# A change to a kernel

A Trainium2 kernel in raw Bass for eight cores. Each change is traced through the code before it is run; then its result is given, and at the end why.

## The inputs

The reference program's inputs, by name, type and shape, before any split over the cores:

~~~text
x: float32 [32, 256, 256]
ctx_1024: float32 [32, 256, 256]
itok_BxS2_4_31999: int32 [32, 256]
ctxb_2048x64: float32 [32, 256, 64]
L0_xattn_A: float32 [64, 64]
L0_xattn_Bmat: float32 [256, 64]
L0_xattn_Cmat: float32 [64, 256]
L0_xattn_W_in: float32 [256, 256]
L0_xattn_b_in: float32 [256]
L0_xattn_W_qkv: float32 [768, 256]
L0_xattn_b_qkv: float32 [768]
L0_xattn_W_o: float32 [256, 256]
L0_xattn_b_o: float32 [256]
L0_xattn_W_prog: float32 [256, 64]
L0_xattn_b_prog: float32 [256]
L0_xattn_g1: float32 [256]
L0_xattn_beta1: float32 [256]
L0_xattn_g2: float32 [256]
L0_xattn_beta2: float32 [256]
~~~

## The kernel

This version passes the check below. Parts that the changes do not touch are left out, as marked.

~~~python
from contextlib import ExitStack
import concourse.bass as bass
from concourse import mybir
F32 = mybir.dt.float32
F32R = mybir.dt.float32r
ALU = mybir.AluOpType
ACT = mybir.ActivationFunctionType
AX = mybir.AxisListType
P = 128
EPS = 1e-5
CORES = 8
def xattn_seq_kernel(nc, x, ctx_in, probs, A, Bmat, Cmat, W_in, b_in, W_qkv, b_qkv, W_o, b_o,
                     W_prog, b_prog, g1, beta1, g2, beta2, out):
    B, T, H = x.shape
    S = A.shape[0]
    PR = probs.shape[2]
    HD = 32
    NH = H // HD
    NG = H // P
    NJ = P // HD
    NC = T // P
    MR = 3 * HD
    SCALE = float(HD) ** -0.5
    TQ = P // B
    TO = P // B
    NK = T // TO
    HV = HD + 1
    NS = 3
    STACK = 16 * 3
    VECS, WEIGHTS, ROWS = 8, 6, 4
    assert TO == 32 and 2 * S == P
    stack = ExitStack()
    with stack:
        def sb(name, shape, dt=F32):
            return stack.enter_context(nc.sbuf_tensor(name, shape, dt))
        def sem(name):
            return stack.enter_context(nc.semaphore(name))
        def sems(name, n):
            return [sem(f"{name}{i}") for i in range(n)]
# ... lines 40 to 44 left out
        wkv_lo = sb("wkv_lo", [P, NG, 2 * H], F32R)
        woT = sb("woT", [P, NG, H])
        wu = sb("wu", [P, NG, S])
        aT2 = sb("aT2", [P, S])
        c2 = sb("c2", [P, H])
        vecs = sb("vecs", [P, 5, NG])
        bqk_perm = sb("bqk_perm", [P, 4])
# ... lines 52 to 60 left out
        prob_part = sb("prob_part", [P, PR])
        prob_meanT = sb("prob_meanT", [PR, B, TO])
        x_in = sb("x_in", [P, B, NC, H])
        c_in = sb("c_in", [P, B, NC, H])
# ... lines 65 to 76 left out
        neg_max = sb("neg_max", [P, NG, NC, MR + NH])
        first_probs = sb("first_probs", [P, 2 * NG, NJ, TO])
        probs_exp = [sb(f"probs_exp{i}", [P, 2 * NG, NJ, T]) for i in range(B)]
        resid = sb("resid", [P, NK, H])
        rinv = sb("rinv", [P, NH])
        o_sb = sb("o_sb", [P, NH, HD])
        oT_first = sb("oT_first", [P, NG, P])
        oT_pair = [sb(f"oT_pair{i}", [P, NG, 2, B, TO]) for i in range(2)]
        stat2 = sb("stat2", [P, 6])
        mv2 = sb("mv2", [P, 2])
# ... lines 87 to 89 left out
        xn2T = sb("xn2T", [P, NG, P])
        out_sb = sb("out_sb", [P, 2, H])
        yu = sb("yu", [P, NK, B, TO])
        def in_probs(i, rows, first, width):
            return probs_exp[i][0:rows].rearrange("p n j t -> p (n j t)")[:, first:first + width]
        wqkv_nat = in_probs(B - 1, P, 0, 6 * H).rearrange("p (r h) -> p r h", h=H)
        wT = in_probs(B - 1, P, 6 * H, NG * 3 * H).rearrange("p (k c) -> p k c", k=NG)
        prob_in = in_probs(B - 1, P, 12 * H, T // TQ * PR)
        wo_nat = in_probs(B - 2, P, 0, NG * H).rearrange("p (r h) -> p r h", h=H)
        win_nat = in_probs(B - 2, P, NG * H, NG * H).rearrange("p (r h) -> p r h", h=H)
        bmat = in_probs(B - 2, P, 2 * NG * H, NG * S).rearrange("p (r s) -> p r s", s=S)
        a_twice = in_probs(B - 2, S, 5 * H, P)
        wprog_nat = in_probs(B - 2, P, 6 * H, NG * PR).rearrange("p (r s) -> p r s", s=PR)
        wprogT = in_probs(B - 2, PR, 7 * H, H)
        wu_raw = in_probs(B - 2, P, 8 * H, NG * S).rearrange("p (k s) -> p k s", k=NG)
        unit = [stack.enter_context(nc.psum_tensor(f"unit{i}", [P, NJ, T], F32)) for i in range(NS)]
        bank = [stack.enter_context(nc.psum_tensor(f"bank{i}", [P, 2, T], F32)) for i in range(2)]
        flat0 = bank[0][:].rearrange("p a b -> p (a b)")
        values_v = flat0[:, 0:NH * HV].rearrange("p (h d) -> p h d", d=HV)
        pair_v = [values_v, unit[0][:, 2:4].rearrange("p a b -> p (a b)")[:, 0:NH * HV]
                  .rearrange("p (h d) -> p h d", d=HV)]
        u_bank = bank[1][S:P, 1, 0:P]
        turn_bank = bank[1][:, 0, :].rearrange("p (g t) -> p g t", g=NG)
        y_bank = [bank[1][:, 1, :]] + [unit[2][:, 2, :]] * (NK - 1)
        z_bank = unit[0][0:S, 0, 0:B]
        out_bank = [unit[1][:, 2 * i, :] for i in range(2)]
        first_maxT = flat0[:, NH * HV:NH * HV + P]
        first_bank = bank[1][:].rearrange("p a (m t) -> p (a m) t", t=TO)
        clock_bank = unit[2][0:S, 0:2].rearrange("p a b -> p (a b)")
        weights_in = sem("weights_in")
        wqkv_in = sem("wqkv_in")
        norm_in = sem("norm_in")
        vecs_in = sem("vecs_in")
        rows_in = sem("rows_in")
        resid_in = sem("resid_in")
        wkv_ready = sem("wkv_ready")
        wq_ready = sem("wq_ready")
        indicators = sem("indicators")
        bias_psum = sem("bias_psum")
        bias_ready = sem("bias_ready")
        consts_pool = sem("consts_pool")
        consts_dve = sem("consts_dve")
        weights_turned = sem("weights_turned")
        weights_taken = sem("weights_taken")
# ... lines 134 to 175 left out
        o_done = sem("o_done")
        oT_psum = sem("oT_psum")
        oT_done = sem("oT_done")
        y_psum = sem("y_psum")
        x1_done = sem("x1_done")
        dve_stat2 = sem("dve_stat2")
        dve_mv2 = sem("dve_mv2")
        stats2_done = sem("stats2_done")
        pool_pow2 = sem("pool_pow2")
        norm2_done = sem("norm2_done")
        base_done = sem("base_done")
        x2T_psum = sem("x2T_psum")
        x2T_done = sem("x2T_done")
        u_psum = sem("u_psum")
        u_done = sem("u_done")
        out_psum = sem("out_psum")
        out_done = sem("out_done")
        stored = sems("stored", 2)
        z_ready = sem("z_ready")
        y_ready = sem("y_ready")
        def wait(eng, s, value):
            if value > 0:
                eng.wait_ge(s, value)
        uses = []
        for s in range(B):
            uses += [("maxima", s - 1, 1)] if 0 < s < B - 1 else []
            uses += [("scores", s, 0), ("scores", s, 1)]
            uses += [("logits", s - 1, 2), ("logits", s - 1, 3)] if s else []
            uses += [("maxima", s, 0)] if s < B - 1 else []
            uses += [("scores", s, 2), ("scores", s, 3)]
            uses += [("logits", s, 0), ("logits", s, 1)]
        uses += [("logits", B - 1, 2), ("logits", B - 1, 3)]
        def unit_of(what, b, n):
            if what == "maxima" and b == B - 1:
                what, n = "scores", 2 + n
            elif (what, b, n) == ("maxima", B - 2, 1):
                return bank[1]
            return unit[uses.index((what, b, n)) % NS]
        def score_block(b, n):
            return divmod(n, 2) if b < B - 1 else (n % 2, n // 2)
        def x_bank(b):
            return bank[b % 2][:] if b else unit[1][:, 0:2]
        def maxima_spread(b, g):
            return (q_stack[b % NS][MR:MR + NH, :, g],
                    unit_of("maxima", b, g)[MR:MR + NH, 0:1, :].broadcast_to([NH, NJ, T]))
        def first_spread(b, g):
            return (q_stack[b % NS][MR:MR + NH, :, g, 0:TO],
                    first_maxT[MR:MR + NH, 0:TO].unsqueeze(1).broadcast_to([NH, NJ, TO]))
        last_parts = [(slice(0, H // 2), out_bank[(NK - 1) % 2][:, 0:H // 2]), (slice(H // 2, H), turn_bank[:, 0])]
        block = stack.enter_context(nc.Block())
        @block.sync
        def _(sp):
            sp.dma_start(wqkv_nat, W_qkv.rearrange("(r p) h -> p r h", p=P)).then_inc(wqkv_in, 16)
            for n, v in enumerate((g1, beta1)):
                sp.dma_start(vecs[:, n, :], v.rearrange("(g p) -> p g", p=P), allow_slow_non_contiguous=True)\
                    .then_inc(norm_in, 16)
            def load_xc(b):
                sp.dma_start(x_in[:, b], x[b].rearrange("(c p) h -> p c h", p=P)).then_inc(xc_in[b], 16)
                sp.dma_start(c_in[:, b], ctx_in[b].rearrange("(c p) h -> p c h", p=P)).then_inc(xc_in[b], 16)
            def load_small(loads, done):
                for dst, src in loads:
                    sp.dma_start(dst, src, allow_slow_non_contiguous=True).then_inc(done, 16)
            load_xc(1)
            bqk_by_head = b_qkv[0:2 * H].rearrange("(g j d) -> j d g", j=NJ, d=HD)
            vec_loads = [(vecs[:, 2 + n, :], v.rearrange("(g p) -> p g", p=P)) for n, v in enumerate((g2, beta2, b_in))]
            vec_loads += [(bqk_perm[j:P:NJ, :], bqk_by_head[j]) for j in range(NJ)]
            vec_loads += [(bv_nat[:], b_qkv[2 * H:3 * H].rearrange("(g p) -> p g", p=P))]
# ... lines 243 to 256 left out
            row_loads = [
                (bo_row[:], b_o.rearrange("(a h) -> a h", a=1).broadcast_to([P, H])),
                (bprog_row[:], b_prog.rearrange("(a h) -> a h", a=1).broadcast_to([P, H])),
                (c2[0:S, :], Cmat), (c2[S:P, :], Cmat),
            ]
            assert len(row_loads) == ROWS
            def stack_part(b, dst, src, rows, done):
                for r in rows:
                    sp.dma_start(dst[b % NS][HD * r:HD * r + HD].bitcast(F32).rearrange("p j g t -> p j (g t)"),
                                 src[b % 2][:].bitcast(F32).rearrange("p g t -> p (g t)")).then_inc(done[b], 16)
            for b in range(B):
                wait(sp, logit_psum, 4 * (b - NS + 1))
                sp.wait_ge(k_high, b + 1)
                stack_part(b, k_stack, k_hi, (0, 1), k_stacked)
# ... lines 271 to 278 left out
                if b == 1:
                    for i in range(B):
                        sp.dma_start(resid[TO * i:TO * i + TO], x[i].rearrange("(k t) h -> t k h", t=TO))\
                            .then_inc(resid_in, 16)
            for k in range(NK):
                sp.wait_ge(out_done, k + 1 + (k == NK - 1))
                sp.dma_start(out[:, TO * k:TO * k + TO], out_sb[:, k % 2]).then_inc(stored[k % 2], 16)
            for n in range(2):
                sp.wait_ge(stored[n], 16 * (NK // 2))
        @block.gpsimd
        def _(pool):
            pool.memset(ident[:], 0.0).then_inc(consts_pool, 1)
            pool.memset(sel_batch[:], 1.0 / T).then_inc(consts_pool, 1)
            pool.wait_ge(consts_pool, 2)
            pool.affine_select(out=ident[:], in_=ident[:], compare_op=ALU.not_equal, fill=1.0, base=0,
                               pattern=[[-1, P]], channel_multiplier=1).then_inc(consts_pool, 1)
            pool.affine_select(out=sel_batch[:], in_=sel_batch[:], compare_op=ALU.is_ge, fill=0.0, base=0,
                               pattern=[[-TQ, B]], channel_multiplier=1).then_inc(consts_pool, 1)
            pool.wait_ge(consts_pool, 4)
            pool.affine_select(out=sel_batch[:], in_=sel_batch[:], compare_op=ALU.is_ge, fill=0.0, base=TQ - 1,
                               pattern=[[TQ, B]], channel_multiplier=-1).then_inc(consts_pool, 1)
            pool.memset(neg_max[:], 0.0).then_inc(consts_pool, 1)
            pool.wait_ge(consts_pool, 6)
            pool.wait_ge(consts_dve, 1)
            def deviations(b, first=0, last=4):
                pool.wait_ge(stats1_done[b], 1 + (first == 0 and last == 2))
                pool.tensor_tensor(rstd1[:, b, first:last], rstd1[:, b, first:last], minus_half[:, first:last], ALU.pow)\
                    .then_inc(pool_pow1[b], 1)
            def normalise(b, with_c):
                pool.wait_ge(pool_pow1[b], 1 + (b == 0))
                for n, (src, done) in enumerate(((x_in, x_normed), (c_in, c_normed))[0:1 + with_c]):
                    for c in range(NC):
                        m = 2 * n + c
                        last = pool.tensor_scalar(src[:, b, c], src[:, b, c],
                                                  nmean1[:, b, m:m + 1], rstd1[:, b, m:m + 1], ALU.add, ALU.mult)
                    last.then_inc(done[b], 1)
            deviations(0, 2, 4)
            deviations(0, 0, 2)
            normalise(0, False)
            deviations(1)
            normalise(1, False)
            deviations(2)
            normalise(2, True)
            deviations(3)
            normalise(3, True)
            pool.wait_ge(sums_done, 3)
            pool.wait_ge(resid_in, 16 * B)
            pool.tensor_tensor(resid[:], resid[:], bo[:].unsqueeze(1).broadcast_to([P, NK, H]), ALU.add)\
                .then_inc(resid_pre, 1)
            for k in range(NK):
                pool.wait_ge(stats2_done, k + 1)
                pool.tensor_tensor(rstd2[:], rstd2[:], minus_half[:, 0:1], ALU.pow).then_inc(pool_pow2, 1)
                pool.wait_ge(norm2_done, k + 1)
                pool.tensor_tensor(resid[:, k], resid[:, k], mod[:], ALU.add).then_inc(base_done, 1)
        @block.scalar
        def _(act):
# ... lines 335 to 339 left out
            def indicator(n):
                act.activation(k_stack[n][MR:MR + NH], ident[MR:MR + NH, MR:MR + NH]
                               .rearrange("p (g j) -> p j g", j=NJ).unsqueeze(3).broadcast_to([NH, NJ, NG, T]),
                               ACT.Identity).then_inc(indicators, 1)
# ... lines 344 to 357 left out
            def rows_transposed(b):
                act.wait_ge(cT_psum, b + 1)
                wait(act, v_psum, b)
                act.activation(cnT_hi[:], bank[1 - b % 2][:], ACT.Identity).then_inc(cT_done, 1)
                act.wait_ge(xT_psum, b + 1)
                wait(act, q_psum, b)
                act.activation(xnT[:], x_bank(b), ACT.Identity).then_inc(xT_done, 1)
            def keys(b):
                act.wait_ge(k_psum, b + 1)
                act.wait_ge(bias_ready, 1)
                if b >= 2:
                    act.wait_ge(k_stacked[b - 2], STACK)
                for g in range(NG):
                    last = act.activation(k_hi[b % 2][:, g], bank[b % 2][:, g], ACT.Identity, bias=bqk[:, 2 + g:3 + g])
                last.then_inc(k_high, 1)
            def queries(b):
                act.wait_ge(q_psum, b + 1)
                act.wait_ge(bias_ready, 2)
                if b >= 2:
                    act.wait_ge(q_stacked[b - 2], STACK)
                for g in range(NG):
                    last = act.activation(q_hi[b % 2][:, g], bank[1 - b % 2][:, g], ACT.Identity, bias=bqk[:, g:g + 1])
                last.then_inc(q_high, 1)
            def keep_values(b):
                act.wait_ge(v_psum, b + 1)
                act.wait_ge(consts_dve, 3)
                for c in range(NC):
                    last = act.activation(v_aug[:, b, c, :, 0:HD],
                                          bank[b % 2][:, c].rearrange("p (h d) -> p h d", d=HD), ACT.Identity)
                last.then_inc(v_done, 1)
            def spread_maxima(b, g):
                act.wait_ge(maxT_psum, 2 * b + g + 1)
                act.activation(*maxima_spread(b, g), ACT.Identity).then_inc(maxT_done[g], 1)
            def exponentials(b, n):
                if b >= B - 2:
                    act.wait_ge(sums_done, 3)
                act.wait_ge(logit_psum, 4 * b + n + 1)
                act.activation(probs_exp[b][:, n], unit_of("logits", b, n)[:], ACT.Exp, scale=SCALE).then_inc(exp_done, 1)
            def setup_copies(n):
                act.wait_ge(weights_turned, 4 + n)
                if n == 0:
                    for r in range(NG):
                        last = act.activation(woT[:, :, P * r:P * r + P],
                                              unit[0][:, r].rearrange("p (k c) -> p k c", k=NG), ACT.Identity)
                else:
                    for k in range(NG):
                        act.activation(bv[:, k:k + 1], unit[1][:, 1, P + k:P + k + 1], ACT.Identity, bias=bv_nat[:, k:k + 1])
                    act.activation(wprogT, unit[1][0:PR, 0, :], ACT.Identity)
                    act.activation(aT2[:], unit[1][:, 1, 0:S], ACT.Identity)
                    act.activation(prob_meanT[:], unit[1][0:PR, 3, 0:B].unsqueeze(2).broadcast_to([PR, B, TO]), ACT.Identity)
                    nat = unit[1][:, 2, 0:NG * S].rearrange("p (k s) -> p k s", k=NG)
                    for k in range(NG):
                        act.activation(wu[:, k], nat[:, k], ACT.Identity, scale=vecs[:, 2, k:k + 1])
# ... lines 411 to 418 left out
            for s in range(-1, B):
# ... lines 420 to 441 left out
                if s + 2 < B:
                    rows_transposed(s + 2)
                if s == -1:
                    setup_copies(1)
                if s == B - 1:
                    act.wait_ge(first_logits, 2 * NG)
                    act.activation(first_probs[:], first_bank.rearrange("p (n j) t -> p n j t", j=NJ), ACT.Exp, scale=SCALE)\
                        .then_inc(first_exp, 1)
                    spread_maxima(s, 0)
                    act.wait_ge(oT_psum, 1)
                    act.activation(oT_first[:], turn_bank, ACT.Identity).then_inc(oT_done, 1)
                if s >= 0:
                    exponentials(s, 0)
                    exponentials(s, 1)
            exponentials(B - 1, 2)
            exponentials(B - 1, 3)
            for t in range(1, T):
                act.wait_ge(z_ready, t)
                act.activation(yu[0:S, t // TO, :, t % TO], z_bank, ACT.Silu).then_inc(y_ready, 1)
        @block.vector
        def _(dve):
            dve.memset(minus_half[:], -0.5).then_inc(consts_dve, 1)
            dve.memset(table_seed[:], 0.0).then_inc(consts_dve, 1)
            dve.memset(v_aug[:, :, :, :, HD:HV], 1.0).then_inc(consts_dve, 1)
            dve.memset(yu[0:S, 0, :, 0:1], 0.0).then_inc(y_ready, 1)
            def statistics(b, first=0, last=4):
                for m in range(first, last):
                    ins = dve.bn_stats(stat1[:, b, m], (x_in, c_in)[m // NC][:, b, m % NC])
                ins.then_inc(dve_stat1[b], 1)
                dve.wait_ge(dve_stat1[b], 1 + (first == 0 and last == 2))
                for m in range(first, last):
                    ins = dve.bn_aggr(mv1[:, b, m], stat1[:, b, m])
                ins.then_inc(dve_mv1[b], 1)
                dve.wait_ge(dve_mv1[b], 1 + (first == 0 and last == 2))
                dve.tensor_scalar(nmean1[:, b, first:last], mv1[:, b, first:last, 0], -1.0, None, ALU.mult)
                dve.tensor_scalar(rstd1[:, b, first:last], mv1[:, b, first:last, 1], EPS, None, ALU.add)\
                    .then_inc(stats1_done[b], 1)
            def normalise_c(b):
                dve.wait_ge(pool_pow1[b], 1)
                for c in range(NC):
                    m = 2 + c
                    last = dve.tensor_scalar(c_in[:, b, c], c_in[:, b, c],
                                             nmean1[:, b, m:m + 1], rstd1[:, b, m:m + 1], ALU.add, ALU.mult)
                last.then_inc(c_normed[b], 1)
            def context_low(b):
                dve.wait_ge(cT_done, b + 1)
                dve.tensor_tensor(cnT_lo[:], bank[1 - b % 2][:], cnT_hi[:].bitcast(F32), ALU.subtract).then_inc(c_split, 1)
            def keys_low(b):
                if b >= 2:
                    dve.wait_ge(k_stacked[b - 2], STACK)
                dve.wait_ge(k_high, b + 1)
                for g in range(NG):
                    last = dve.scalar_tensor_tensor(k_lo[b % 2][:, g], bank[b % 2][:, g], bqk[:, 2 + g:3 + g],
                                                    k_hi[b % 2][:, g].bitcast(F32), ALU.add, ALU.subtract)
                last.then_inc(k_split, 1)
            def queries_low(b):
                if b >= 2:
                    dve.wait_ge(q_stacked[b - 2], STACK)
                dve.wait_ge(q_high, b + 1)
                for g in range(NG):
                    last = dve.scalar_tensor_tensor(q_lo[b % 2][:, g], bank[1 - b % 2][:, g], bqk[:, g:g + 1],
                                                    q_hi[b % 2][:, g].bitcast(F32), ALU.add, ALU.subtract)
                last.then_inc(q_split, 1)
            dve.wait_ge(c0_in, 16)
# ... lines 506 to 519 left out
            dve.wait_ge(bias_psum, 1)
            dve.tensor_tensor(bqk[:, 2:4], unit[0][:, 0, 2:4], bqk_perm[:, 2:4], ALU.add).then_inc(bias_ready, 1)
            context_low(0)
            dve.wait_ge(xc_in[1], 32)
            statistics(1)
            dve.wait_ge(bias_psum, 2)
            dve.tensor_tensor(bqk[:, 0:2], unit[0][:, 0, 0:2], bqk_perm[:, 0:2], ALU.add).then_inc(bias_ready, 1)
            keys_low(0)
            queries_low(0)
            normalise_c(1)
            dve.wait_ge(weights_in, 16 * WEIGHTS)
            dve.tensor_reduce(prob_part[:], prob_in.rearrange("p (t s) -> p s t", s=PR), AX.X, ALU.add)\
                .then_inc(consts_dve, 1)
            dve.wait_ge(xc_in[2], 32)
# ... lines 534 to 538 left out
            def divide_first():
                dve.wait_ge(o_psum, 1)
                dve.reciprocal(rinv[:], values_v[:, :, HD]).then_inc(dve_rinv, 1)
                dve.wait_ge(dve_rinv, 1)
                dve.tensor_tensor(o_sb[:], values_v[:, :, 0:HD], rinv[:].unsqueeze(2).broadcast_to([P, NH, HD]),
                                  ALU.mult).then_inc(o_done, 1)
            def divide_pair(w, half):
                n = 2 * w + half + 1
                dve.wait_ge(pair_psum, n)
                dve.reciprocal(rinv[:], pair_v[half][:, :, HD]).then_inc(pair_rinv, 1)
                dve.wait_ge(pair_rinv, n)
                dve.tensor_tensor(o_sb[:], pair_v[half][:, :, 0:HD], rinv[:].unsqueeze(2).broadcast_to([P, NH, HD]),
                                  ALU.mult).then_inc(pair_o_done, 1)
            def keep_pair(w, half):
                dve.wait_ge(pairT_psum, 2 * w + half + 1)
                for g in range(NG):
                    dve.tensor_copy(oT_pair[w % 2][:, g, :, 2 * half:2 * half + 2],
                                    turn_bank[:, g].rearrange("p (b i t) -> p i b t", b=2, i=2)).then_inc(pairT_done, 1)
            def spread_maxima(b, g):
                dve.wait_ge(maxT_psum, 2 * b + g + 1)
                dve.tensor_copy(*maxima_spread(b, g)).then_inc(maxT_done[g], 1)
            def setup_sums():
                dve.wait_ge(rows_in, 16 * ROWS)
                dve.wait_ge(weights_turned, 6)
                rest = unit_of("maxima", 0, 0)
                dve.tensor_tensor(bo[:], rest[:, 2], bo_row[:], ALU.add).then_inc(sums_done, 1)
                dve.tensor_tensor(mod[:], rest[:, 3], bprog_row[:], ALU.add).then_inc(sums_done, 1)
                dve.wait_ge(maxT_done[0], 1)
                dve.tensor_copy(bu[S:P, :], rest[S:P, 1, 0:1]).then_inc(sums_done, 1)
            def maximum(b, n):
                g, c = score_block(b, n)
                dve.wait_ge(score_psum, 4 * b + n + 1)
                dve.wait_ge(consts_pool, 6)
                wait(dve, maxT_psum, 2 * (b - 1) + g + 1)
                dve.tensor_reduce(neg_max[:, g, c, MR + NJ * g:MR + NJ * g + NJ], unit_of("scores", b, n)[:],
                                  AX.X, ALU.max, negate=True).then_inc(max_done, 1)
            for s in range(B):
                if 1 <= s < B - 1:
# ... lines 577 to 597 left out
            def make_rows(k):
                dve.wait_ge(y_psum, k + 1)
                dve.wait_ge(resid_pre, 1)
                dve.tensor_tensor(resid[:, k], y_bank[k], resid[:, k], ALU.add).then_inc(x1_done, 1)
                dve.wait_ge(x1_done, k + 1)
                dve.bn_stats(stat2[:], resid[:, k]).then_inc(dve_stat2, 1)
                dve.wait_ge(dve_stat2, k + 1)
                dve.bn_aggr(mv2[:], stat2[:]).then_inc(dve_mv2, 1)
                dve.wait_ge(dve_mv2, k + 1)
                dve.tensor_scalar(nmean2[:], mv2[:, 0:1], -1.0, None, ALU.mult)
                dve.tensor_scalar(rstd2[:], mv2[:, 1:2], EPS, None, ALU.add).then_inc(stats2_done, 1)
                dve.wait_ge(pool_pow2, k + 1)
                dve.tensor_scalar(xn2[:], resid[:, k], nmean2[:], rstd2[:], ALU.add, ALU.mult).then_inc(norm2_done, 1)
            def make_input(k):
                dve.wait_ge(x2T_psum, k + 1)
                dve.tensor_copy(xn2T[:], turn_bank).then_inc(x2T_done, 1)
                dve.wait_ge(u_psum, k + 1)
                dve.tensor_scalar(yu[S:P, k].rearrange("p b t -> p (b t)"), u_bank, bu[S:P, :], None, ALU.add)\
                    .then_inc(u_done, 1)
            def output(k):
                dve.wait_ge(out_psum, k + 1)
                dve.wait_ge(base_done, k + 1)
                wait(dve, stored[k % 2], 16 * (k // 2))
                dve.tensor_tensor(out_sb[:, k % 2], out_bank[k % 2], resid[:, k], ALU.add).then_inc(out_done, 1)
            make_rows(0)
            make_input(0)
            for half in range(2):
                divide_pair(0, half)
                keep_pair(0, half)
            make_rows(1)
            make_input(1)
            divide_pair(1, 0)
            keep_pair(1, 0)
            for k in range(2, NK):
                make_rows(k)
                if k < NK - 1:
                    divide_pair((k + 1) // 2, 1 - k % 2)
                make_input(k)
                if k < NK - 1:
                    keep_pair((k + 1) // 2, 1 - k % 2)
                output(k - 2)
            output(NK - 2)
            k = NK - 1
            dve.wait_ge(base_done, NK)
            dve.wait_ge(stored[k % 2], 16 * (k // 2))
            for n, (cols, src) in enumerate(last_parts):
                dve.wait_ge(out_psum, NK + n)
                dve.tensor_tensor(out_sb[:, k % 2, cols], src, resid[:, k, cols], ALU.add).then_inc(out_done, 1)
        @block.tensor
        def _(pe):
            def transposes(src, b, dst):
                for c in range(NC):
                    for k in range(NG):
                        last = pe.transpose(dst[:, k, P * c:P * c + P], src[:, b, c, P * k:P * k + P], ident[:])
                return last
            def raise_clock(n):
                for _ in range(n):
                    pe.matmul(bank[0][:, 0, 0:P], ident[:], ident[:], start=True, stop=True)
            pe.wait_ge(consts_pool, 3)
            raise_clock(8)
            pe.wait_ge(wqkv_in, 16)
            for r in range(6):
                dst = unit[r // 2][:].rearrange("p a b -> p (a b)")
                for k in range(NG):
                    c = 256 * (r % 2) + P * k
# ... lines 663 to 665 left out
            def shift_bias(dst, blocks):
                for n, r in enumerate(blocks):
                    for k in range(NG):
                        last = pe.matmul(dst[:, n:n + 1], wT[:, k, P * r:P * r + P], vecs[:, 1, k:k + 1],
                                         start=(k == 0), stop=(k == NG - 1))
                return last
            def setup_rest(n):
                if n == 0:
                    pe.wait_ge(weights_in, 16 * WEIGHTS)
                    pe.wait_ge(bias_ready, 2)
                    for r in range(NG):
                        for k in range(NG):
                            last = pe.transpose(unit[0][:, r, P * k:P * k + P], wo_nat[:, r, P * k:P * k + P], ident[:])
                elif n == 1:
                    pe.wait_ge(vecs_in, 16 * VECS)
                    for r in range(NG):
                        pe.transpose(unit[1][0:PR, 0, P * r:P * r + P], wprog_nat[:, r], ident[:])
                    pe.transpose(unit[1][:, 1, 0:S], a_twice, ident[0:S, 0:S])
                    last = shift_bias(unit[1][:, 1, P:P + 2], (4, 5))
                elif n == 2:
                    for k in range(NG):
                        for m in range(NG):
                            pe.matmul(unit[1][:, 2, S * k:S * k + S], win_nat[:, m, P * k:P * k + P], bmat[:, m],
                                      start=(m == 0), stop=(m == NG - 1))
                    pe.wait_ge(consts_dve, 4)
                    pe.wait_ge(consts_pool, 5)
                    last = pe.matmul(unit[1][0:PR, 3, 0:B], prob_part[:], sel_batch[:], start=True, stop=True)
                else:
                    rest = unit_of("maxima", 0, 0)
                    wait_unit("maxima", 0, 0)
                    for k in range(NG):
                        pe.matmul(rest[S:P, 1, 0:1], wu_raw[:, k], vecs[:, 3, k:k + 1], start=(k == 0), stop=False)
                    for m in range(NG):
                        pe.matmul(rest[S:P, 1, 0:1], bmat[:, m], vecs[:, 4, m:m + 1],
# ... lines 700 to 707 left out
            def context_transposed(b):
                pe.wait_ge(c_normed[b], 1)
                wait(pe, v_done, b)
                transposes(c_in, b, bank[1 - b % 2]).then_inc(cT_psum, 1)
            def x_transposed(b):
                pe.wait_ge(x_normed[b], 1)
                wait(pe, q_split, b)
                transposes(x_in, b, x_bank(b)).then_inc(xT_psum, 1)
            def product3(bnk, left, right, b):
                for n, (a, w) in enumerate(((0, 0), (0, 1), (1, 0))):
                    if a:
                        pe.wait_ge(c_split, b + 1)
                    elif b == 0:
                        pe.wait_ge(wkv_ready, NG * (w + 1))
                    for m in range(2):
                        for k in range(NG):
                            last = pe.matmul(bnk[:, m], left(a, w, k, m), right(a, w, k),
                                             start=(n == 0 and m == 0 and k == 0),
                                             stop=(n == 2 and m == 1 and k == NG - 1))
                return last
            def keys(b):
                if b:
                    pe.wait_ge(xT_done, b + 1)
                pe.wait_ge(cT_done, b + 1)
                product3(bank[b % 2], lambda a, w, k, g: (wkv_hi, wkv_lo)[w][:, k, P * g:P * g + P],
                         lambda a, w, k: (cnT_hi, cnT_lo)[a][:, k], b).then_inc(k_psum, 1)
            def queries(b):
                pe.wait_ge(xT_done, b + 1)
                pe.wait_ge(c_split, b + 1)
                for g in range(NG):
                    for k in range(NG):
                        last = pe.matmul(bank[1 - b % 2][:, g], wq[:, k, P * g:P * g + P], xnT[:, k],
                                         start=(k == 0), stop=(k == NG - 1))
                last.then_inc(q_psum, 1)
            def project_values(b):
                pe.wait_ge(k_split, b + 1)
                product3(bank[b % 2], lambda a, w, k, c: (cnT_hi, cnT_lo)[a][:, k, P * c:P * c + P],
                         lambda a, w, k: (wkv_hi, wkv_lo)[w][:, k, H:2 * H], b).then_inc(v_psum, 1)
            def wait_unit(what, b, n):
                at = uses.index((what, b, n))
                if at >= NS:
                    what, b, n = uses[at - NS]
                    if what == "scores":
                        pe.wait_ge(max_done, 4 * b + n + 1)
                    elif what == "logits":
                        pe.wait_ge(exp_done, 4 * b + n + 1)
                    else:
                        pe.wait_ge(maxT_done[n], b + 1)
                else:
                    pe.wait_ge(weights_taken, (7, 8, 6)[at])
            def scores(b, n):
                g, c = score_block(b, n)
                if n == 0:
                    pe.wait_ge(q_stacked[b], STACK)
                    pe.wait_ge(k_stacked[b], STACK)
                wait_unit("scores", b, n)
                for j in range(NJ):
                    last = pe.matmul(unit_of("scores", b, n)[:, j], q_stack[b % NS][0:MR, j, g, P * c:P * c + P],
                                     k_stack[b % NS][0:MR, j, g], start=True, stop=True)
                last.then_inc(score_psum, 1)
            def maxima(b, g):
                if ("maxima", b, g) in uses:
                    wait_unit("maxima", b, g)
                pe.wait_ge(max_done, 4 * b + 2 * g + 2 if b < B - 1 else 4 * b + g + 3)
                for c in range(NC):
                    last = pe.transpose(unit_of("maxima", b, g)[0:MR + NH, 0, P * c:P * c + P], neg_max[:, g, c], ident[:])
                last.then_inc(maxT_psum, 1)
            def logits(b, n):
                g, c = divmod(n, 2)
                wait_unit("logits", b, n)
                pe.wait_ge(sums_done, 3)
                pe.wait_ge(indicators, min(b + 1, NS))
                pe.wait_ge(maxT_done[g], b + 1)
                for j in range(NJ):
                    last = pe.matmul(unit_of("logits", b, n)[:, j], k_stack[b % NS][0:MR + NH, j, g, P * c:P * c + P],
                                     q_stack[b % NS][0:MR + NH, j, g], start=True, stop=True)
                last.then_inc(logit_psum, 1)
            def first_maxima(b, g):
                pe.wait_ge(max_done, 4 * b + g + 1)
                pe.transpose(first_maxT[0:MR + NH], neg_max[:, g, 0], ident[:]).then_inc(first_maxT_psum, 1)
            def first_tile_logits(b, n):
                g, c = divmod(n, 2)
                pe.wait_ge(first_maxT_done[g], 1)
                for j in range(NJ):
                    last = pe.matmul(first_bank[:, NJ * n + j], k_stack[b % NS][0:MR + NH, j, g, P * c:P * c + P],
                                     q_stack[b % NS][0:MR + NH, j, g, 0:TO], start=True, stop=True)
                last.then_inc(first_logits, 1)
# ... lines 795 to 797 left out
            context_transposed(0)
            shift_bias(unit[0][:, 0, 2:4], (2, 3)).then_inc(bias_psum, 1)
            x_transposed(0)
            for s in range(-1, B - 1):
                if s == -1:
                    keys(0)
                    shift_bias(unit[0][:, 0, 0:2], (0, 1)).then_inc(bias_psum, 1)
                    pe.wait_ge(wq_ready, 1)
                    queries(0)
# ... lines 807 to 836 left out
            def values_first(b):
                for h in range(NH):
                    g, j = divmod(h, NJ)
                    for c in range(NC):
                        if b == B - 1:
                            weights = first_probs[:, 2 * g + c, j]
                        else:
                            weights = probs_exp[b][:, 2 * g + c, j, 0:TO]
                        last = pe.matmul(values_v[TO * b:TO * b + TO, h], weights, v_aug[:, b, c, h],
                                         start=(c == 0), stop=(c == NC - 1), tile_position=(0, TO * b))
                return last
            def window_start(w):
                return min(TO + 2 * TO * w, T - 2 * TO)
            def values_pair(w, half, first, last):
                if first == 0 and w:
                    pe.wait_ge(pair_o_done, 2 * (w - 1) + half + 1)
                at = window_start(w)
                for n in range(first, last):
                    side, h, c = n // (NH * NC), n // NC % NH, n % NC
                    g, j = divmod(h, NJ)
                    b = 2 * half + side
                    prod = pe.matmul(pair_v[half][2 * TO * side:2 * TO * side + 2 * TO, h],
                                     probs_exp[b][:, 2 * g + c, j, at:at + 2 * TO], v_aug[:, b, c, h],
                                     start=(c == 0), stop=(c == NC - 1), tile_position=(0, 2 * TO * side))
                    if n == 2 * NH * NC - 1:
                        prod.then_inc(pair_psum, 1)
            def out_transposed():
                pe.wait_ge(o_done, 1)
                for g in range(NG):
                    last = pe.transpose(turn_bank[:, g], o_sb[:].rearrange("p h d -> p (h d)")[:, P * g:P * g + P],
                                        ident[:])
                last.then_inc(oT_psum, 1)
            def pair_transposed(w, half):
                pe.wait_ge(pair_o_done, 2 * w + half + 1)
                pe.wait_ge(u_done, 1 if w == 0 else 2)
                for g in range(NG):
                    last = pe.transpose(turn_bank[:, g], o_sb[:].rearrange("p h d -> p (h d)")[:, P * g:P * g + P],
                                        ident[:])
                last.then_inc(pairT_psum, 1)
            def out_project(k, part):
                cols, g = slice(H // 2 * (part // 2), H // 2 * (part // 2) + H // 2), part % 2
                if k == 0:
                    if part == 0:
                        pe.wait_ge(oT_done, 1)
                    left = oT_first[:, g]
                else:
                    w = (k - 1) // 2
                    first = TO * k - window_start(w)
                    if part == 0:
                        pe.wait_ge(pairT_done, NG * (2 * w + 2))
                    left = oT_pair[w % 2][:, g, first // TO].rearrange("p b t -> p (b t)")
                prod = pe.matmul(y_bank[k][:, cols], left, woT[:, g, cols], start=(g == 0), stop=(g == NG - 1))
                if part == 3:
                    prod.then_inc(y_psum, 1)
            def norm_transposed(k):
                pe.wait_ge(norm2_done, k + 1)
                for g in range(NG):
                    last = pe.transpose(turn_bank[:, g], xn2[:, P * g:P * g + P], ident[:])
                last.then_inc(x2T_psum, 1)
            def scan_input(k, g):
                if g == 0:
                    pe.wait_ge(x2T_done, k + 1)
                prod = pe.matmul(u_bank, wu[:, g], xn2T[:, g], start=(g == 0), stop=(g == NG - 1))
                if g == NG - 1:
                    prod.then_inc(u_psum, 1)
            def output(k, part):
                if part == 0:
                    wait(pe, out_done, k - 1)
                cols = slice(H // 2 * part, H // 2 * part + H // 2)
                prod = pe.matmul(out_bank[k % 2][:, cols], yu[:, k].rearrange("p b t -> p (b t)"), c2[:, cols],
                                 start=True, stop=True)
                if part == 1:
                    prod.then_inc(out_psum, 1)
            def keep_clock(columns, dst):
                pe.matmul(dst[:, 0:columns], wkv_hi[:, 0, 0:HD], wkv_hi[:, 0, 0:columns], start=True, stop=True)
            def keep_clock_tiled(columns):
                pe.matmul(clock_bank[:, 0:columns], aT2[:], woT[:, 0, 0:columns], start=True, stop=True)
            def turned(src, part):
                g, side = divmod(part, 2)
                at = P * g + S * side
                return pe.matmul(turn_bank[S * side:S * side + S, g], src[:, at:at + S], ident[:],
                                 start=True, stop=True, tile_position=(0, S * side))
            def pair_turned(k, part):
                if part == 0:
                    pe.wait_ge(pair_o_done, k + 2)
                    pe.wait_ge(u_done, k + 1)
                prod = turned(o_sb[:].rearrange("p h d -> p (h d)"), part)
                if part == 3:
                    prod.then_inc(pairT_psum, 1)
            def norm_turned(k, part):
                if part == 0:
                    pe.wait_ge(norm2_done, k + 1)
                prod = turned(xn2[:], part)
                if part == 3:
                    prod.then_inc(x2T_psum, 1)
            def out_project_tiled(k, part):
                side, n, g = part // 4, part // 2 % 2, part % 2
                w = (k - 1) // 2
                if part == 0:
                    pe.wait_ge(pairT_done, NG * (2 * w + 2))
                cols = slice(H // 2 * n, H // 2 * n + H // 2)
                left = oT_pair[w % 2][:, g, (TO * k - window_start(w)) // TO, 2 * side:2 * side + 2]
                prod = pe.matmul(y_bank[k][S * side:S * side + S, cols], left.rearrange("p b t -> p (b t)"), woT[:, g, cols],
                                 start=(g == 0), stop=(g == NG - 1), tile_position=(0, S * side))
                if part == 7:
                    prod.then_inc(y_psum, 1)
            def output_tiled(k, part):
                if part == 0:
                    wait(pe, out_done, k - 1)
                side, n = divmod(part, 2)
                cols = slice(H // 2 * n, H // 2 * n + H // 2)
                prod = pe.matmul(out_bank[k % 2][S * side:S * side + S, cols],
                                 yu[:, k, 2 * side:2 * side + 2].rearrange("p b t -> p (b t)"), c2[:, cols],
                                 start=True, stop=True, tile_position=(0, S * side))
                if part == 3:
                    prod.then_inc(out_psum, 1)
            e = B - 1
            free_bank = bank[1][0:HD].rearrange("p a b -> p (a b)")
            scores(e, 0)
            pe.wait_ge(q_split, B)
            pe.wait_ge(v_done, B)
            maxima(e - 1, 1)
            pe.wait_ge(exp_done, 4 * (e - 1))
            values_first(0)
            scores(e, 1)
            for b in range(1, e - 1):
                values_first(b)
            keep_clock(512, free_bank)
            logits(e - 1, 2)
            first_maxima(e, 0)
# ... lines 967 to 982 left out
            values_first(e).then_inc(o_psum, 1)
            maxima(e, 1)
            keep_clock(512, clock_bank[0:HD])
            keep_clock(256, clock_bank[0:HD])
            out_transposed()
            logits(e, 0)
            logits(e, 1)
            for part in range(4):
                out_project(0, part)
            logits(e, 2)
            logits(e, 3)
            values_pair(0, 0, 0, 16)
            norm_transposed(0)
            values_pair(0, 0, 16, 24)
            scan_input(0, 0)
            scan_input(0, 1)
            values_pair(0, 0, 24, 32)
            pe.wait_ge(exp_done, 4 * B)
            output_slots = {k: (17, 18, 26, 27) for k in range(3, NK)}
            output_slots.update({2: (2, 23, 26, 27), NK: (3, 4, 5, 6)})
            def four_values(w, half, n):
                values_pair(w, half, 4 * n, 4 * n + 4)
                keep_clock_tiled(64)
            def beside_step_first(at):
                if at in (1, 2, 4, 5, 6, 7, 8, 9):
                    four_values(0, 1, at - 1 - (at > 3))
                elif at == 3:
                    pair_transposed(0, 0)
                elif at == 12:
                    pair_transposed(0, 1)
                elif 14 <= at < 18:
                    out_project(1, at - 14)
                elif 18 <= at < 25 or at == 26:
                    four_values(1, 0, at - 18 - (at > 25))
                elif at == 25:
                    norm_transposed(1)
                elif at in (27, 28):
                    scan_input(1, at - 27)
                    keep_clock_tiled(64)
                else:
                    keep_clock_tiled(208)
            def beside_step(k, at):
                late = k == 2
                if k < NK and 1 + 2 * late <= at < 9 + 2 * late:
                    out_project_tiled(k, at - 1 - 2 * late)
                    keep_clock_tiled(64)
                elif late and at == 1:
                    pair_transposed(1, 0)
                elif k < NK - 1 and 9 + 2 * late <= at < 17 + 2 * late:
                    four_values((k + 1) // 2, 1 - k % 2, at - 9 - 2 * late)
                elif k < NK and 19 <= at < 23:
                    norm_turned(k, at - 19)
                    keep_clock_tiled(64)
                elif k < NK and at in (24, 25):
                    scan_input(k, at - 24)
                    keep_clock_tiled(64)
                elif k < NK - 1 and at >= 28:
                    pair_turned(k, at - 28)
                    keep_clock_tiled(64)
                elif at in output_slots[k]:
                    output_tiled(k - 2, output_slots[k].index(at))
                    keep_clock_tiled(64)
                else:
                    keep_clock_tiled(208)
            for t in range(1, T):
                k, at = t // TO + 1, t % TO
                pe.wait_ge(y_ready, t)
                if (t - 1) % TO == 0:
                    pe.wait_ge(u_done, (t - 1) // TO + 1)
                pe.matmul(z_bank, aT2[:], yu[:, (t - 1) // TO, :, (t - 1) % TO], start=True, stop=True).then_inc(z_ready, 1)
                if k == 1:
                    beside_step_first(at)
                else:
                    beside_step(k, at)
            pe.wait_ge(out_done, NK - 2)
            pe.wait_ge(y_ready, T)
            for cols, dst in last_parts:
                pe.matmul(dst, yu[:, NK - 1].rearrange("p b t -> p (b t)"), c2[:, cols], start=True, stop=True)\
                    .then_inc(out_psum, 1)
_BATCHED = {"x", "ctx_1024", "ctxb_2048x64"}
_INS = ["x", "ctx_1024", "ctxb_2048x64", "L0_xattn_A", "L0_xattn_Bmat", "L0_xattn_Cmat",
        "L0_xattn_W_in", "L0_xattn_b_in", "L0_xattn_W_qkv", "L0_xattn_b_qkv", "L0_xattn_W_o", "L0_xattn_b_o",
        "L0_xattn_W_prog", "L0_xattn_b_prog", "L0_xattn_g1", "L0_xattn_beta1", "L0_xattn_g2", "L0_xattn_beta2"]
def kernel(**inputs):
    import numpy as np
    import concourse.bacc as bacc
    from concourse import mybir as mb
    from concourse.bass_utils import run_bass_kernel_spmd
    nc = bacc.Bacc("TRN2", target_bir_lowering=False, num_devices=CORES)
    share = inputs["x"].shape[0] // CORES
    maps, args = [{} for _ in range(CORES)], []
    for name in _INS:
        a = np.ascontiguousarray(inputs[name])
        for core in range(CORES):
            maps[core][f"in_{name}"] = np.ascontiguousarray(a[core * share:(core + 1) * share]) if name in _BATCHED else a
        one = maps[0][f"in_{name}"]
        args.append(nc.dram_tensor(f"in_{name}", one.shape, mb.dt.from_np(one.dtype), kind="ExternalInput").ap())
    out = nc.dram_tensor("out_0", (share,) + inputs["x"].shape[1:], mb.dt.float32, kind="ExternalOutput").ap()
# ... lines 1081 to 1084 left out
~~~

## The check

Each version is built for the chip and then run in the instruction-level simulator with its race detector on. The run must end, and the outputs must be finite and agree with the reference within bounds. A version can fail by a data race, a semaphore race, a deadlock, NaN or inf, wrong values, a read of memory that it has not written, or a refusal by the build. The simulator fills memory that was never written with NaN and refuses most reads of bytes that still belong to an earlier tile.

## Change 1, to the kernel above

~~~diff
--- before.py
+++ after.py
@@ -111,8 +111,8 @@
         u_bank = bank[1][S:P, 1, 0:P]
         turn_bank = bank[1][:, 0, :].rearrange("p (g t) -> p g t", g=NG)
         y_bank = [bank[1][:, 1, :]] + [unit[2][:, 2, :]] * (NK - 1)
-        z_bank = unit[0][0:S, 0, 0:B]
-        out_bank = [unit[1][:, 2 * i, :] for i in range(2)]
+        z_tile = [unit[i][0:S, 0, 0:P].rearrange("p (b t) -> p b t", t=TO) for i in range(2)]
+        out_bank = unit[1][:, 2, :]
         first_maxT = flat0[:, NH * HV:NH * HV + P]
         first_bank = bank[1][:].rearrange("p a (m t) -> p (a m) t", t=TO)
         clock_bank = unit[2][0:S, 0:2].rearrange("p a b -> p (a b)")
@@ -221,7 +221,7 @@
         def first_spread(b, g):
             return (q_stack[b % NS][MR:MR + NH, :, g, 0:TO],
                     first_maxT[MR:MR + NH, 0:TO].unsqueeze(1).broadcast_to([NH, NJ, TO]))
-        last_parts = [(slice(0, H // 2), out_bank[(NK - 1) % 2][:, 0:H // 2]), (slice(H // 2, H), turn_bank[:, 0])]
+        last_parts = [(slice(0, H // 2), out_bank[:, 0:H // 2]), (slice(H // 2, H), turn_bank[:, 0])]
         block = stack.enter_context(nc.Block())
         @block.sync
         def _(sp):
@@ -457,7 +457,7 @@
             exponentials(B - 1, 3)
             for t in range(1, T):
                 act.wait_ge(z_ready, t)
-                act.activation(yu[0:S, t // TO, :, t % TO], z_bank, ACT.Silu).then_inc(y_ready, 1)
+                act.activation(yu[0:S, t // TO, :, t % TO], z_tile[(t - 1) // TO % 2][:, :, (t - 1) % TO], ACT.Silu).then_inc(y_ready, 1)
         @block.vector
         def _(dve):
             dve.memset(minus_half[:], -0.5).then_inc(consts_dve, 1)
@@ -618,7 +618,7 @@
                 dve.wait_ge(out_psum, k + 1)
                 dve.wait_ge(base_done, k + 1)
                 wait(dve, stored[k % 2], 16 * (k // 2))
-                dve.tensor_tensor(out_sb[:, k % 2], out_bank[k % 2], resid[:, k], ALU.add).then_inc(out_done, 1)
+                dve.tensor_tensor(out_sb[:, k % 2], out_bank, resid[:, k], ALU.add).then_inc(out_done, 1)
             make_rows(0)
             make_input(0)
             for half in range(2):
@@ -903,14 +903,18 @@
                 if part == 0:
                     wait(pe, out_done, k - 1)
                 cols = slice(H // 2 * part, H // 2 * part + H // 2)
-                prod = pe.matmul(out_bank[k % 2][:, cols], yu[:, k].rearrange("p b t -> p (b t)"), c2[:, cols],
+                prod = pe.matmul(out_bank[:, cols], yu[:, k].rearrange("p b t -> p (b t)"), c2[:, cols],
                                  start=True, stop=True)
                 if part == 1:
                     prod.then_inc(out_psum, 1)
             def keep_clock(columns, dst):
                 pe.matmul(dst[:, 0:columns], wkv_hi[:, 0, 0:HD], wkv_hi[:, 0, 0:columns], start=True, stop=True)
             def keep_clock_tiled(columns):
-                pe.matmul(clock_bank[:, 0:columns], aT2[:], woT[:, 0, 0:columns], start=True, stop=True)
+                pe.matmul(clock_bank[:, 0:columns], aT2[0:S], woT[0:S, 0, 0:columns], start=True, stop=True)
+            def input_products(k):
+                pe.wait_ge(u_done, k + 1)
+                pe.matmul(z_tile[k % 2].rearrange("p b t -> p (b t)"), aT2[S:P], yu[S:P, k].rearrange("p b t -> p (b t)"),
+                          start=True, stop=False, tile_position=(S, 0), skip_group_check=True)
             def turned(src, part):
                 g, side = divmod(part, 2)
                 at = P * g + S * side
@@ -942,10 +946,10 @@
                     prod.then_inc(y_psum, 1)
             def output_tiled(k, part):
                 if part == 0:
-                    wait(pe, out_done, k - 1)
+                    wait(pe, out_done, k)
                 side, n = divmod(part, 2)
                 cols = slice(H // 2 * n, H // 2 * n + H // 2)
-                prod = pe.matmul(out_bank[k % 2][S * side:S * side + S, cols],
+                prod = pe.matmul(out_bank[S * side:S * side + S, cols],
                                  yu[:, k, 2 * side:2 * side + 2].rearrange("p b t -> p (b t)"), c2[:, cols],
                                  start=True, stop=True, tile_position=(0, S * side))
                 if part == 3:
@@ -998,6 +1002,7 @@
             scan_input(0, 1)
             values_pair(0, 0, 24, 32)
             pe.wait_ge(exp_done, 4 * B)
+            input_products(0)
             output_slots = {k: (17, 18, 26, 27) for k in range(3, NK)}
             output_slots.update({2: (2, 23, 26, 27), NK: (3, 4, 5, 6)})
             def four_values(w, half, n):
@@ -1019,6 +1024,9 @@
                 elif at in (27, 28):
                     scan_input(1, at - 27)
                     keep_clock_tiled(64)
+                elif at == 30:
+                    input_products(1)
+                    keep_clock_tiled(64)
                 else:
                     keep_clock_tiled(208)
             def beside_step(k, at):
@@ -1038,7 +1046,12 @@
                     keep_clock_tiled(64)
                 elif k < NK - 1 and at >= 28:
                     pair_turned(k, at - 28)
-                    keep_clock_tiled(64)
+                    if at == 30:
+                        input_products(k)
+                    else:
+                        keep_clock_tiled(64)
+                elif k == NK - 1 and at == 30:
+                    input_products(k)
                 elif at in output_slots[k]:
                     output_tiled(k - 2, output_slots[k].index(at))
                     keep_clock_tiled(64)
@@ -1049,12 +1062,13 @@
                 pe.wait_ge(y_ready, t)
                 if (t - 1) % TO == 0:
                     pe.wait_ge(u_done, (t - 1) // TO + 1)
-                pe.matmul(z_bank, aT2[:], yu[:, (t - 1) // TO, :, (t - 1) % TO], start=True, stop=True).then_inc(z_ready, 1)
+                pe.matmul(z_tile[(t - 1) // TO % 2][:, :, (t - 1) % TO], aT2[0:S], yu[0:S, (t - 1) // TO, :, (t - 1) % TO],
+                          start=False, stop=True, skip_group_check=True).then_inc(z_ready, 1)
                 if k == 1:
                     beside_step_first(at)
                 else:
                     beside_step(k, at)
-            pe.wait_ge(out_done, NK - 2)
+            pe.wait_ge(out_done, NK - 1)
             pe.wait_ge(y_ready, T)
             for cols, dst in last_parts:
                 pe.matmul(dst, yu[:, NK - 1].rearrange("p b t -> p (b t)"), c2[:, cols], start=True, stop=True)\
~~~

### Trace

1. Hunks in the diff's order.
 - (a) `z_bank` becomes two tiles `z_tile[0..1]`, in `unit[0]` and `unit[1]`, partitions 0-63, columns 0-127; the two-entry `out_bank` becomes `unit[1][:, 2, :]`.
 - (b) `last_parts` takes the single `out_bank`.
 - (c) ACT reads column `(t - 1) % TO` of `z_tile[(t - 1) // TO % 2]`.
 - (d) DVE `output` reads the single `out_bank`.
 - (e) PE `output` writes the single bank; `keep_clock_tiled` uses `aT2[0:S]` and `woT[0:S]`; `input_products(k)` is new and waits on `u_done`.
 - (f) `output_tiled` waits `out_done` for `k` in place of `k - 1`.
 - (g) `input_products(0)` comes after the wait on `exp_done`.
 - (h) `input_products(1)` goes at `at == 30` of the first block, and `input_products(k)` at 30 for k = 2..7.
 - (i) The scan step contracts over `[0:S]` with `start=False`; the tail waits `out_done` 7.

2. Shapes and banks. `TO == 32` gives B = 4, and S = 64. `score_block` and the bias slices fit NG = 2, H = 256, T = 256, so NK = 8. Each `unit` is 4 x 256 fp32 = 4 KiB, two banks. `z_tile[0]` is in the first bank of `unit[0]`, `z_tile[1]` in the first bank of `unit[1]`, and `out_bank` in the second bank of `unit[1]`. `pair_v[1]` is in the second bank of `unit[0]`. `clock_bank` and `y_bank[1:]` are the two banks of `unit[2]`. No live user shares a bank with a z tile. ACT reading `z_tile[1]` beside DVE reading `out_bank` touches two different banks.

3. Arithmetic. The old step was `aT2[:]` over 128 rows. The new one is `aT2[S:P]` with `yu[S:P, k]` for 32 times at once, then `aT2[0:S]` with `yu[0:S]` added per time. The tile is `(b t)`, so column index [:, :, i] is 4 columns with a stride of 32, the order of `yu[:, k]` flattened. The sum is the same. The state half of time 0 is the DVE memset of `yu[0:S, 0, :, 0:1]`, counted by `y_ready` 1.

4. Does `start=False` add? `input_products` has `start=True` over 128 columns on partitions 0-63. The Trainium skill's PSUM page says the start clears the bits of the bank on those quadrants, and the write sets them for the written columns. A later step finds them set and adds. No other group in either bank clears them between, since `out_bank` is in another bank. Values close, provided the input product has landed first.

5. Reuse of the z tiles. `input_products(2)` is issued at t = 62 and rewrites `z_tile[0]`, last read by ACT at t = 32. PE has waited `y_ready` 62 by then, and ACT's read for t = 32 is the increment to 33. For k = 7, t = 222 rewrites `z_tile[1]`, last read at t = 192. Both are ordered. `input_products(0)` follows `exp_done` 16, so every exponential has read its unit.

6. `u_done` progress. `input_products(1)` at t = 30 waits for 2; `scan_input(1, .)` is issued at 27 and 28, and DVE's `make_input(1)` needs only `x2T_psum` 2 (at 25) and `u_psum` 2. For k = 2, norm parts are at 19-22, scan parts at 24 and 25, and 30 waits for 3. DVE's `make_rows(2)`, `divide_pair(1, 1)`, `make_input(2)` need nothing issued after 30: `pair_psum` 4 comes from slots 11-18. For k = 7, `at == 30` passes the `k < NK - 1` branch and reaches the new `elif`. No cycle.

7. The single output bank. `output_tiled(0)` sits in block 2 and waits for nothing. `output_tiled(1)` in block 3 at 17 waits `out_done` 1; DVE's `output(0)` follows `keep_pair(1, 1)`, whose `pairT_psum` 4 comes from block 2 slots 28-31. `output_tiled(5)` in block 7 waits 5, from DVE's `output(4)` in iteration 6. `output_tiled(6)` in block 8 at 3 waits 6; `output(5)` follows `make_input(7)`, fed by block 7 slots 24 and 25. The tail waits 7, reached by `output(6)` after slot 6 of block 8. Every write of `out_bank` thus follows the previous DVE read. `stored` and SP waits keep their counts. This closes without a deadlock.

8. Operand legality. `aT2[S:P]` and `yu[S:P, k]` both start at partition 64, and the output starts at partition 0, matching `tile_position=(S, 0)`. The step's operands start at partition 0, so its row tile is 0. A stationary of 64 x 64 and 128 output columns stay in one bank. `skip_group_check=True` is given on both halves. `keep_clock_tiled` reads the lower halves of tensors it already read.

9. PE neighbours. The input product runs on array rows 64-127, the step on rows 0-63: different row tiles with the same output bank and quadrants 0-1. The PSUM page warns that two TensorE writes from different row tiles into one bank and quadrant collide, and that software must order them; issue order alone is not offered as protection here. Is there a completion wait between each pair?

10. Middle blocks. `input_products(k)` is issued at t = 32(k-1) + 30 into `z_tile[k % 2]`. The steps t = 32(k-1) + 31 and t = 32k write the other tile. The first step into this tile is t = 32k + 1, which waits `y_ready` 32k + 1. That count needs ACT's activation for t = 32k, which needs `z_ready` 32k from a PE matmul issued after the input product. The TensorE page says matmuls end in program order, so the product has landed. For k = 1: issued at 30, used at 33 behind `y_ready` 33. Closed for k = 1..7.

11. First block. `input_products(0)` has no increment. Next on the queue comes `t = 1`: `pe.wait_ge(y_ready, 1)`, met by the DVE memset at the start of the kernel, and `pe.wait_ge(u_done, 1)`, already met inside `input_products(0)` itself. Then the step matmul on row tile 0 writes `z_tile[0][:, :, 0]`. Nothing stands between the two: no semaphore counts the product's completion, and no other matmul intervenes. The step both overlaps the product in the bank and accumulates on column 0 that the product must have written. The later PE order argument of step 10 has no intervening round trip here. The suspicion stays open and becomes the finding: a possible bank conflict and an unordered write pair on `unit[0]`, partitions 0-63.

12. Does `keep_clock_tiled` add another case? It is on row tile 0 and writes `clock_bank`, a different bank from both z tiles. `pair_turned` and `output_tiled` contract over all 128 rows into `bank[1]` and `out_bank`. None meets a row-64 product in one bank.

13. Weighing. Deadlock, reuse of banks and values in blocks 1-7 close on quoted lines. The one open place is `input_products(0)` followed at once by step 1 on another row tile in the same bank. It occurs on every schedule as issued, at the start of the scan, before any output. How the detector treats two TensorE writes on different row tiles is not stated by the Trainium skill, so some chance of passing remains. The expected failure is a data race of the PSUM-conflict kind.

Verdict before the run: it fails with a data race (chance of passing: 40 in 100).

### Result

The version failed with a data race.

~~~text
PsumBankConflict: PSUM bank conflict (core 0): PE WRITE(unit0) and the earlier PE WRITE(unit0) both use PSUM bank 0, partitions 0-31, and nothing orders them: the earlier instruction is PE instruction #474 and engine PE is only synchronized with PE instructions through #465. PSUM collision: two Tensor Engine matmuls from different row tiles (stationary operands at SBUF partitions 64 and 0, tiling mode 64x64) write the same PSUM bank quadrant (partitions 0-63 and 0-63) without ordering. The PE array runs different row tiles of one tiling mode concurrently; on trn2 this is NRT error 1004 (PSUM_COLLISION) at 4 or more fp32 columns per matmul and silently wrong sums at 1-2 columns.
Prior Instruction I-1962 :  PE Matmult wait:S[u_done]>=1 out=[dt.float32@unit0_set:[[1024, 64], [1, 128]]] in=[dt.float32@yu_set+65536:[[1024, 64], [1, 128]], dt.float32@aT2_set+4096:[[64, 64], [1, 64]]] start_tensor_calc=True stop_tensor_calc=False tile_size=(64, 64) tile_position=(64, 0) 
Current Instruction I-1965 :  PE Matmult wait:S[u_done]>=1 out=[dt.float32@unit0_set:[[1024, 64], [32, 4]]] in=[dt.float32@yu_set:[[1024, 64], [32, 4]], dt.float32@aT2_set:[[64, 64], [1, 64]]] start_tensor_calc=False stop_tensor_calc=True tile_size=(64, 64) tile_position=(0, 0)  update:S[z_ready]++1
~~~

## Trying a fix

Step 11 found it: #474 is I-1962, `input_products(0)` on row tile 64; I-1965 is step 1 on row tile 0. Both write unit0's bank 0, while PE is synchronized only through #465. The product must signal completion, and each tile's first step must wait for it.

~~~diff
--- before.py
+++ after.py
@@ -193,4 +193,5 @@
         stored = sems("stored", 2)
         z_ready = sem("z_ready")
+        products_psum = sem("products_psum")
         y_ready = sem("y_ready")
         def wait(eng, s, value):
@@ -915,5 +916,5 @@
                 pe.wait_ge(u_done, k + 1)
                 pe.matmul(z_tile[k % 2].rearrange("p b t -> p (b t)"), aT2[S:P], yu[S:P, k].rearrange("p b t -> p (b t)"),
-                          start=True, stop=False, tile_position=(S, 0), skip_group_check=True)
+                          start=True, stop=False, tile_position=(S, 0), skip_group_check=True).then_inc(products_psum, 1)
             def turned(src, part):
                 g, side = divmod(part, 2)
@@ -1062,5 +1063,5 @@
                 pe.wait_ge(y_ready, t)
                 if (t - 1) % TO == 0:
-                    pe.wait_ge(u_done, (t - 1) // TO + 1)
+                    pe.wait_ge(products_psum, (t - 1) // TO + 1)
                 pe.matmul(z_tile[(t - 1) // TO % 2][:, :, (t - 1) % TO], aT2[0:S], yu[0:S, (t - 1) // TO, :, (t - 1) % TO],
                           start=False, stop=True, skip_group_check=True).then_inc(z_ready, 1)
~~~

Product k brings `products_psum` to k + 1, and step 32k + 1 waits for that count, so the two row tiles cannot overlap. The product precedes the wait on PE's queue and already waited for `u_done` k + 1, so no cycle arises. One more semaphore is used. Products 1 to 7 follow waits that cover the tile's older steps. The remaining risk is a second conflict or a value error that the first message hid. Chance of passing: 88 in 100.

The patched version passed the check.

The pass confirms that waiting for the product's own completion removes the reported conflict; no further fault showed. The patched version was not run on a chip. The patch cures the fault and gives up no part of the change. "the two row tiles cannot overlap" is too wide: product 1, issued at t = 30, may still run beside a step, but in another bank. For k = 1 to 7 `y_ready` already gave the order, so the new wait adds none. The printed code shows no other place to mend.

## Why change 1 failed

The rule that decides the case is on the Trainium skill's PSUM page: software must order TensorE writes from different row tiles of one tiling mode into one bank and quadrant, and issue order does not keep them apart. Before the change, one matmul over all 128 rows did each step, so no second row tile existed.

A chip is exposed to the same fault: the PSUM page gives error 1004 at 4 or more columns (chip run of this kernel: not run).

The trace in hindsight. Step 11 decided it, after step 9 had raised the row-tile rule. Step 10 holds and rightly leaves only k = 0 open. The result settles step 13's doubt about the detector: it reports two unordered TensorE writes from different row tiles of one tiling mode in one PSUM bank quadrant. Bank reuse, `out_done` counts and the deadlock question (steps 5 to 7) fit the patched version's pass, which keeps those lines. It replaces the `u_done` wait in the scan loop, and nothing is lost there: the step reads only `yu[0:S]`, and the product still waits on `u_done`. The finding of step 11 rested on no left-out line, though some of the exponentials that step 5 counts are called in lines left out; the values of B, S and T in step 2 agree with the strides and counts in the message.

To carry over. When two matmuls on different row tiles of the array write the same quadrant of one PSUM bank, as when one matmul is split into two that accumulate, check for each pair, the first trip included, that a wait that can be met only after the first matmul's completion stands before the second.
